# A change to a kernel

A Trainium2 kernel in raw Bass. Each change is traced through the code before it is run; then its result is given, and at the end why.

## The inputs

From the reference program:

~~~python
kernel_name = 'mk_seq_preln_d2_jaxref_r8_95cc84'
~~~

The reference program's inputs, by name, type and shape:

~~~text
L0_attn_X_embed: float32 [8, 512, 128]
L0_attn_Wq: float32 [128, 128]
L0_attn_bq: float32 [128]
L0_attn_Wk: float32 [128, 128]
L0_attn_bk: float32 [128]
L0_attn_Wv: float32 [128, 128]
L0_attn_bv: float32 [128]
L0_ffn_wqkv: float32 [2, 128, 1536]
L0_ffn_q_scale: float32 [2, 64]
L0_ffn_k_scale: float32 [2, 64]
L0_ffn_wo: float32 [2, 512, 128]
L0_ffn_ln_g: float32 [2, 128]
L0_ffn_ln_b: float32 [2, 128]
L0_ffn_w1: float32 [2, 128, 682]
L0_ffn_b1: float32 [2, 682]
L0_ffn_w2: float32 [2, 341, 128]
L0_ffn_b2: float32 [2, 128]
L1_attn_Wq: float32 [128, 128]
L1_attn_Wk: float32 [128, 128]
L1_attn_Wv: float32 [128, 128]
L1_attn_Wo: float32 [128, 128]
L1_ffn_gate_w: float32 [128, 8]
L1_ffn_w_gate: float32 [8, 128, 256]
L1_ffn_w_up: float32 [8, 128, 256]
L1_ffn_w_down: float32 [8, 256, 128]
L1_ffn_ws_gate: float32 [128, 256]
L1_ffn_ws_up: float32 [128, 256]
L1_ffn_ws_down: float32 [256, 128]
~~~

## The kernel

This version passes the check below. Parts that the changes do not touch are left out, as marked.

~~~python
from contextlib import ExitStack
import numpy as np
import concourse.bass as bass
from concourse import mybir
from concourse.alu_op_type import AluOpType as ALU
ACT = mybir.ActivationFunctionType
AX = mybir.AxisListType
F32 = mybir.dt.float32
BF16 = mybir.dt.bfloat16
U32 = mybir.dt.uint32
P = 128
SEQS, T = 8, 512
NT = T // P
LAYERS = 2
HEADS, DH = 8, 64
WINDOW = 64
NW = T // WINDOW
INNER = HEADS * DH
NP = INNER // P
HID = 341
HC, HT = 3, 114
CH, CD = 16, 8
RH = 8
EXPERTS, MH = 8, 256
ALL = EXPERTS + 1
SLOTS = 3
NEG = -(2.0 ** 100)
EPS = 1e-5
ROWS_QK, ROWS_ALL = 96, 128
def layer_steps(l):
    names = ["qk0", "v01", "qk1", "v23", "qk2", "qk3"] + [f"{n}{m}" for n in ("tn", "sm") for m in range(NT)] + \
        ["pt0", "pt1", "pv0", "pt2", "pv1", "pt3", "pv2", "pv3", "wo", "mean", "var", "hn", "w10", "w11", "w12", "w2"]
    return [f"{n}.{l}" for n in names]
FRONT = ["ln", "xn", "tp", "qkv", "scores", "x1", "xn2", "tp2"] + layer_steps(0) + layer_steps(1) + ["out"]
MAX_STEPS, EXP_STEPS = 6, 3
BACK = ["ln", "xn", "tp", "qkv", "parts"] + [
    f"{n}.{r}" for r in range(2) for n in
    ["pack"] + [f"max{i}" for i in range(MAX_STEPS)] + ["maxT", "mrow"] + [f"s0{i}" for i in range(EXP_STEPS)] +
    ["pv0"] + [f"s1{i}" for i in range(EXP_STEPS)] + ["pv1"]
] + ["turn", "otp", "wo", "xn2", "tp2", "route"] + [
    name for e in range(ALL) for name in [f"moe{e}"] + [f"dn{e - 1}"] * (e > 0)
] + [f"dn{ALL - 1}", "out"]
ORDER = ("BBBBFFFBFFFBFFFFFBFBBBBBBBFFFBFBBFBBBBFFFBBFFBFBFFBFBFFBFBFBBFFFBFBFFFBFBFFBFFBFBFFBFBFFBFBFBFBFBFBF"
         "FBBBFBFFBBBBFFBBFBFBFBBBFBFBFBFFF")
MAX_FILLS = [(0, [0, 1, 2, 3]), (0, [4, 5, 6, 7])] + [(1, [h, h + 1]) for h in range(0, RH, 2)] + \
    [(t, [h]) for t in (2, 3) for h in range(RH)]
EXP_FILLS = [f for a in (0, 2) for f in ([(a, 0)], [(a + 1, 0)], [(a, 1), (a, 3)], [(a + 1, 1), (a + 1, 3)],
                                         [(a, 2), (a + 1, 2)])]
def exp_places():
    out = {}
    for n, fill in enumerate(EXP_FILLS):
        at = 0
        for hd, kk in fill:
            out[(hd, kk)] = (n, at)
            at += T - kk * P
    return out
EXP_AT = exp_places()
class Half:
    def __init__(self, program):
        self.program = program
        self.step = next(program, None)
    def run(self, step):
        if self.step == step:
            self.step = next(self.program, None)
def run_alone(half, steps):
    for step in steps:
        half.run(step)
    assert half.step is None, half.step
def run_halves(engine, front, back):
    run_alone(Half(front(0)), FRONT)
    with engine.Fori(0, SEQS - 1) as t:
        halves = {"F": Half(front(t + 1)), "B": Half(back(t))}
        steps = {"F": iter(FRONT), "B": iter(BACK)}
        for half in ORDER:
            halves[half].run(next(steps[half]))
        for half in "FB":
            assert next(steps[half], None) is None and halves[half].step is None, halves[half].step
    run_alone(Half(back(SEQS - 1, last=True)), BACK)
class Signal:
    def __init__(self, nc, ctx, name, per, unit=1):
        self.sem, self.name, self.per, self.unit = ctx.enter_context(nc.semaphore(name)), name, per, unit
    def at(self, s, k):
        assert 1 <= k <= self.per, (self.name, k)
        return (s * self.per + k) * self.unit
class Chain(Signal):
    def start(self):
        self.k = 0
    def one(self):
        self.k += 1
        return 1
    def now(self, s):
        return self.at(s, self.k)
def finish(chain):
    assert chain.k == chain.per, f"{chain.name} {chain.k} != {chain.per}"
def program(nc, io, out):
    ctx = ExitStack()
    with ctx:
        def sb(name, shape, dt=F32):
            return ctx.enter_context(nc.sbuf_tensor(name, shape, dt))
        def sig(name, per, unit=1):
            return Signal(nc, ctx, name, per, unit)
        def chain(name, per):
            return Chain(nc, ctx, name, per)
# ... lines 104 to 118 left out
        cw = sb("cw", [P, 4, P])
# ... lines 120 to 127 left out
        consts = sb("consts", [P, 2])
# ... lines 129 to 141 left out
        kt = sb("kt", [P, NP, WINDOW + T])
        v = sb("v", [P, NT, INNER])
        v2 = sb("v2", [P, NT, INNER])
        small = sb("small", [P, 176])
        x2 = sb("x2", [P, NT, P])
        axt = qt[:, 0, :]
        aqt, akt = qt[:, 1, :], qt[:, 2, :]
# ... lines 149 to 153 left out
        qk = work1[:, :].rearrange("p (a b) -> p a b", a=NT)
        part = [work2[:, 1024 * i:1024 * (i + 1)] for i in range(2)]
        sq = [work2[:, 2048 + 1024 * i:3072 + 1024 * i] for i in range(2)]
        ss = small[:, 16:80].rearrange("p (a b) -> p a b", a=NT)
        rn = small[:, 80:144].rearrange("p (a b) -> p a b", a=NT)
        pr = work1[:, :].rearrange("p (m a c b) -> p m a c b", m=NT, a=2, b=P)
        pt = work2[:, :].rearrange("p (m a c b) -> p m a c b", m=NT, a=2, b=P)
        pmax = small[:, 144:176].rearrange("p (m b) -> p m b", m=NT)
        pbias = sb("pbias", [P, NT, HEADS])
        psum_ = sb("psums", [P, NT, HEADS])
        prec = sb("prec", [P, NT, HEADS])
        hg = work1[0:HT, 0:HC * T].rearrange("p (a b) -> p a b", a=HC)
        gel = [work1[0:HT, HC * T + i * T:HC * T + (i + 1) * T] for i in range(2)]
        dc, dsq, drs = (work1[:, (5 + i) * T:(6 + i) * T] for i in range(3))
# ... lines 168 to 174 left out
        brs = sb("brs", [P, 2, NT])
        bxt = sb("bxt", [P, T])
        x3 = sb("x3", [P, NT, P])
        pq = sb("pq", [P, RH, T], BF16)
        pk = sb("pk", [P, RH, T], BF16)
        va = sb("va", [P, NT, CH, 32])
        ctmp = sb("ctmp", [P, 4, T])
        big = sb("big", [P, 10, T])
        cmax = sb("cmax", [P, 2, RH, NT])
        mrow = sb("mrow", [RH * NT, 3, P], BF16)
        mrem = sb("mrem", [RH * NT, 2, P])
        outb = x3
        qkf, qkr = ctmp[:, 0:2, :], ctmp[:, 2:4, :]
        oc = ctmp
        parts = big[:, 0:3, :].bitcast(BF16).rearrange("p a (b c) -> p a b c", b=2)
        on = bxn
        ont = bxt
        crec = sb("crec", [P, CH])
# ... lines 193 to 198 left out
        fpair = [ctx.enter_context(nc.psum_tensor(f"ps{2 * i}", [P, 2, T], F32))[:, :, :] for i in range(2)]
        fb = [fpair[i // 2][:, i % 2, :] for i in range(4)]
        bb = [ctx.enter_context(nc.psum_tensor(f"ps{i}", [P, T], F32))[:, :] for i in range(4, 8)]
        scr = nc.dram_tensor("scr_parts", [3, 2, CH, CD, T], BF16).ap()
        scrm = nc.dram_tensor("scr_max", [3, RH * NT, P], BF16).ap()
        loaded = ctx.enter_context(nc.semaphore("constants_loaded"))
        ready_v = ctx.enter_context(nc.semaphore("vector_constants_ready"))
        ready_p = ctx.enter_context(nc.semaphore("gpsimd_constants_ready"))
        x3_free = ctx.enter_context(nc.semaphore("x3_free"))
# ... lines 208 to 212 left out
        l_v = sig("l_v_evacuated", LAYERS * 4)
        l_sq, l_rq, l_ss = sig("l_squares", LAYERS * 8), sig("l_q_products", LAYERS * 4), sig("l_square_sums", LAYERS * 4)
        l_rot, l_add = sig("l_rotary_products", LAYERS * 4), sig("l_rotary_sum", LAYERS * 4)
        l_ssc, l_rn, l_kn = sig("l_norms_guarded", LAYERS * 4), sig("l_inverse_norms", LAYERS * 4), sig("l_k_normalised", LAYERS * 4)
        l_v2 = sig("l_v_shifted", LAYERS * 2, 16)
        l_tq, l_tk = sig("l_q_turned", LAYERS * 4), sig("l_k_turned", LAYERS * 4)
        l_qt, l_kt = sig("l_qt", LAYERS * 4), sig("l_kt", LAYERS * 4)
# ... lines 220 to 222 left out
        l_pv, l_ot = sig("l_pv", LAYERS * 8), sig("l_ot", LAYERS * 4)
        l_wo, l_h1 = sig("l_wo", LAYERS), sig("l_h1", LAYERS)
        l_mean, l_dc, l_dsq, l_var = sig("l_mean", LAYERS), sig("l_centred", LAYERS), sig("l_centred_sq", LAYERS), sig("l_var", LAYERS)
        l_ve = sig("l_var_guarded", LAYERS)
        l_drs, l_dn, l_hn = sig("l_rstd", LAYERS), sig("l_dn", LAYERS), sig("l_hn", LAYERS)
        l_g, l_a, l_gelu, l_hg = sig("l_g", LAYERS * 3), sig("l_a", LAYERS * 3), sig("l_gelu", LAYERS * 3), sig("l_hg", LAYERS * 3)
        l_w2, l_h2 = sig("l_w2", LAYERS), sig("l_h2", LAYERS)
        f_ft, f_x2 = sig("f_out_turned", 1), sig("f_x2", 1)
        fv, fp = chain("front_vector", 6 + 4 * LAYERS), chain("front_gpsimd", 2)
        b_stats, b_rstd, b_xn, b_tp, b_xt = (sig(n, 2) for n in ("b_stats", "b_rstd", "b_xn", "b_turned", "b_xt"))
        c_qkv, c_qkf, c_v = sig("c_qkv", 3), sig("c_qkf", 2), sig("c_v", 1)
        c_parts, c_saved = sig("c_parts", 1), sig("c_parts_saved", 1, 16)
        c_packed = sig("c_packed", 2 * 18, 16)
        c_s1, c_m = sig("c_max_scores", 2 * 22), sig("c_row_max", 2 * 22)
        c_mt, c_mr = sig("c_max_turned", 2), sig("c_max_parts", 2)
        c_msaved, c_mpacked = sig("c_max_saved", 2, 16), sig("c_max_packed", 2, 16)
        c_s2, c_e = sig("c_scores", 4 * 10), sig("c_exp", 4 * 10)
# ... lines 240 to 246 left out
        bv, bp = chain("back_vector", 30), chain("back_gpsimd", 2)
# ... lines 248 to 257 left out
        def _(pe):
# ... lines 259 to 261 left out
            def mm(o, a, b, start=True, stop=True):
                return nc.tensor.matmul(o, a, b, start=start, stop=stop, skip_group_check=True)
            def turn_tiles(bank, src):
                for tt in range(NT):
                    i = nc.tensor.transpose(bank[:, tt * P:(tt + 1) * P], src(tt), ident[:, :])
                return i
# ... lines 268 to 287 left out
                    def project_qk(m):
                        for j in (1, 0):
                            mm(fb[2 * (m % 2) + j], hs[:, m * P:(m + 1) * P],
                               wqkv[:, l, j * INNER:(j + 1) * INNER]).then_inc(l_qk.sem, 1)
                    def project_v(m, bank):
                        mm(fb[bank], hs[:, m * P:(m + 1) * P], wqkv[:, l, 2 * INNER:3 * INNER]).then_inc(l_vp.sem, 1)
# ... lines 294 to 346 left out
                    def turn_probs(m):
                        pe.wait_ge(l_pn.sem, l_pn.at(s, 4 * l + m + 1))
                        for a in range(2):
                            turn_tiles(fb[2 * min(m, 1) + a], lambda c: pr[:, m, a, c, :]).then_inc(l_pt.sem, 1)
# ... lines 351 to 415 left out
            def back(s, last=False):
# ... lines 417 to 420 left out
                pe.wait_ge(b_xt.sem, b_xt.at(s, 1))
                mm(bb[1], cw[:, 0, :], bxt[:, :]).then_inc(c_qkv.sem, 1)
                mm(bb[2], cw[:, 1, :], bxt[:, :]).then_inc(c_qkv.sem, 1)
                for tt in range(NT):
                    i = mm(bb[3][:, tt * P:(tt + 1) * P], bxt[:, tt * P:(tt + 1) * P], cw[:, 2, :])
                i.then_inc(c_qkv.sem, 1)
                for r in range(2):
                    for n, (t, heads) in enumerate(MAX_FILLS):
                        if n % 4 == 0:
                            yield f"max{n // 4}.{r}"
                        if n == 0:
                            pe.wait_ge(c_packed.sem, c_packed.at(s, 18 * (r + 1)))
                            if r == 0:
                                pe.wait_ge(c_qkf.sem, c_qkf.at(s, 2))
                                pe.wait_ge(c_v.sem, c_v.at(s, 1))
# ... lines 436 to 439 left out
                            pe.wait_ge(c_m.sem, c_m.at(s, 22 * r + n - 3))
                        for j, hd in enumerate(heads):
                            at, cols = j * (t + 1) * P, (t + 1) * P
                            mm(bb[n % 4][:, at:at + cols], pq[0:ROWS_QK, hd, t * P:(t + 1) * P], pk[0:ROWS_QK, hd, 0:cols],
                               stop=False)
                            i = mm(bb[n % 4][:, at + t * P:at + cols], identb[:, :], causal_qk, start=False)
                        i.then_inc(c_s1.sem, 1)
# ... lines 447 to 450 left out
                    def scores(g, n):
                        k = 10 * (2 * r + g) + n
                        if n == 0 and g == 0:
                            pe.wait_ge(c_mr.sem, c_mr.at(s, r + 1))
                            pe.wait_ge(c_mpacked.sem, c_mpacked.at(s, r + 1))
                        if k % 20 >= 3:
                            pe.wait_ge(c_e.sem, c_e.at(s, k - 2))
                        bank = bb[k % 20 % 3]
                        at = 0
                        for hd, kk in EXP_FILLS[n]:
                            hh = 4 * g + hd
                            cols = T - kk * P
                            mm(bank[:, at:at + cols], pk[:, hh, kk * P:(kk + 1) * P], pq[:, hh, kk * P:T], stop=False)
                            i = mm(bank[:, at:at + P], identb[:, :], causal_kq, start=False)
                            at += cols
                        i.then_inc(c_s2.sem, 1)
                    for g in range(2):
                        for n in range(len(EXP_FILLS)):
# ... lines 469 to 505 left out
                def down(e):
                    pe.wait_ge(m_hid.sem, m_hid.at(s, 2 * e + 2))
                    if e == 0:
                        pe.wait_ge(r_m.sem, r_m.at(s, 1))
                    else:
                        pe.wait_ge(m_sum.sem, m_sum.at(s, e))
                    for tt in range(NT):
                        for c in range(2):
                            i = mm(bb[3][:, tt * P:(tt + 1) * P], hid[e % 2][:, c, tt * P:(tt + 1) * P],
                                   mw[:, e % SLOTS, 2 * MH + c * P:2 * MH + (c + 1) * P], start=(c == 0), stop=(c == 1))
                    i.then_inc(m_d.sem, 1)
# ... lines 517 to 534 left out
        def _(act):
            def front(s):
# ... lines 537 to 553 left out
                for l in range(LAYERS):
                    def squares(m):
                        act.wait_ge(l_qk.sem, l_qk.at(s, 8 * l + 2 * m + 1))
                        if m >= 2:
                            act.wait_ge(l_ss.sem, l_ss.at(s, 4 * l + m - 1))
                        nc.scalar.activation(sq[m % 2][:, INNER:2 * INNER], fb[2 * (m % 2) + 1], ACT.Square).then_inc(l_sq.sem, 1)
                        act.wait_ge(l_rq.sem, l_rq.at(s, 4 * l + m + 1))
                        nc.scalar.activation(sq[m % 2][:, 0:INNER], fb[2 * (m % 2)], ACT.Square).then_inc(l_sq.sem, 1)
                    def keep_v(m, bank):
                        act.wait_ge(l_vp.sem, l_vp.at(s, 4 * l + m + 1))
                        nc.scalar.copy(v[:, m, :], fb[bank][:, :]).then_inc(l_v.sem, 1)
# ... lines 565 to 593 left out
                    def keep_turned(m):
                        act.wait_ge(l_pt.sem, l_pt.at(s, 8 * l + 2 * m + 2))
                        nc.scalar.copy(pt[:, m, 1, :, :].rearrange("p a b -> p (a b)"), fb[2 * min(m, 1) + 1][:, :]).then_inc(l_pta.sem, 1)
                    def keep_out(m):
                        act.wait_ge(l_pv.sem, l_pv.at(s, 8 * l + 2 * m + 2))
                        nc.scalar.copy(qt[:, :, m * P:(m + 1) * P],
                                       fb[m % 2][:, :].rearrange("p (a b) -> p a b", b=P)).then_inc(l_ot.sem, 1)
# ... lines 601 to 618 left out
                    nc.scalar.activation(dsq, dc, ACT.Square).then_inc(l_dsq.sem, 1)
                    yield f"var.{l}"
                    act.wait_ge(l_var.sem, l_var.at(s, l + 1))
                    nc.scalar.activation(drs, fb[2][:, :], ACT.Identity, bias=consts[:, 0:1]).then_inc(l_ve.sem, 1)
                    yield f"hn.{l}"
                    act.wait_ge(l_dn.sem, l_dn.at(s, l + 1))
                    nc.scalar.activation(hn, dc, ACT.Identity, bias=lnb[:, l:l + 1], scale=lng[:, l:l + 1]).then_inc(l_hn.sem, 1)
                    for c in range(HC):
                        yield f"w1{c}.{l}"
# ... lines 628 to 630 left out
                        nc.scalar.activation(gel[c % 2], fb[2 * c % 4][0:HT, :], ACT.Gelu,
                                                              bias=b1[:, l, 1, c:c + 1]).then_inc(l_gelu.sem, 1)
            def back(s, last=False):
                yield "tp"
                act.wait_ge(b_tp.sem, b_tp.at(s, 1))
                nc.scalar.copy(bxt[:, :], bb[0][:, :]).then_inc(b_xt.sem, 1)
                yield "qkv"
                act.wait_ge(c_qkv.sem, c_qkv.at(s, 1))
                nc.scalar.activation(qkf[:, 0, :], bb[1][:, :], ACT.Copy, scale=float(CD) ** -0.5).then_inc(c_qkf.sem, 1)
                act.wait_ge(c_qkv.sem, c_qkv.at(s, 2))
                nc.scalar.copy(qkf[:, 1, :], bb[2][:, :]).then_inc(c_qkf.sem, 1)
                for r in range(2):
                    for g in range(2):
                        gg = 2 * r + g
                        for n in range(len(EXP_FILLS)):
                            if n % 4 == 0:
                                yield f"s{g}{n // 4}.{r}"
                            if n == 0 and gg:
                                act.wait_ge(c_pv.sem, c_pv.at(s, gg))
                            k = 10 * gg + n
                            act.wait_ge(c_s2.sem, c_s2.at(s, k + 1))
                            nc.scalar.activation(big[:, n, :], bb[k % 20 % 3][:, :], ACT.Exp).then_inc(c_e.sem, 1)
                        yield f"pv{g}.{r}"
                        act.wait_ge(c_pv.sem, c_pv.at(s, gg + 1))
                        nc.scalar.copy(oc[:, gg, :], bb[3][:, :]).then_inc(c_oc.sem, 1)
                yield "otp"
                act.wait_ge(c_ont.sem, c_ont.at(s, 1))
                nc.scalar.copy(ont[:, :], bb[0][:, :]).then_inc(c_onx.sem, 1)
                yield "tp2"
                act.wait_ge(b_tp.sem, b_tp.at(s, 2))
                nc.scalar.copy(bxt[:, :], bb[2][:, :]).then_inc(b_xt.sem, 1)
                yield "route"
                act.wait_ge(r_m.sem, r_m.at(s, 1))
                nc.scalar.activation(rt[:, 1, :, :], rt[:, 0, :, :], ACT.Exp).then_inc(r_e.sem, 1)
                for e in range(ALL):
                    yield f"moe{e}"
                    for c in range(2):
                        n = 4 * e + 2 * c
                        act.wait_ge(m_g.sem, m_g.at(s, 2 * e + c + 1))
                        if e >= 2:
                            act.wait_ge(m_hid.sem, m_hid.at(s, 2 * e - 3 + c))
                        elif e == 0 and c == 0:
                            act.wait_ge(c_pv.sem, c_pv.at(s, 4))
                        nc.scalar.activation(silu[e % 2][:, c, :], bb[n % 3][:, :], ACT.Silu).then_inc(m_silu.sem, 1)
            run_halves(act, front, back)
        @block.vector
        def _(dve):
# ... lines 678 to 688 left out
            cp(maskb[:, :], maskf)
            cp(identb[:, :], ident[:, :])
            nc.vector.memset(consts[:, 0:1], EPS)
            nc.vector.memset(consts[:, 1:2], -0.5).then_inc(ready_v, 1)
            dve.wait_ge(ready_v, 1)
            dve.wait_ge(ready_p, 2)
            def moments(s, k, src, st, mv, stats, order):
                for tt in range(NT):
                    i = nc.vector.bn_stats(st[:, tt, :], src[:, tt, :])
                i.then_inc(order.sem, order.one())
                dve.wait_ge(order.sem, order.now(s))
                nc.vector.memset(pause[:, :], 0.0)
                for tt in range(NT):
                    i = nc.vector.bn_aggr(mv[:, tt, :], st[:, tt, :])
                i.then_inc(stats.sem, 1)
                dve.wait_ge(stats.sem, stats.at(s, k))
            def normalise(s, k, src, xn, mv, rs, rstd, out_sig):
                dve.wait_ge(rstd.sem, rstd.at(s, k))
                for tt in range(NT):
                    i = ts(xn[:, tt, :], src[:, tt, :], mv[:, tt, 0:1], rs[:, 1, tt:tt + 1], ALU.subtract, ALU.mult)
                i.then_inc(out_sig.sem, 1)
            def front(s):
# ... lines 711 to 741 left out
                for l in range(LAYERS):
                    def rotary(m):
                        for j in range(2):
                            if j == 0:
                                dve.wait_ge(l_qk.sem, l_qk.at(s, 8 * l + 2 * m + 2))
                            else:
                                dve.wait_ge(l_sq.sem, l_sq.at(s, 8 * l + 2 * m + 1))
                            if j == 0 and m >= 2:
                                dve.wait_ge(l_add.sem, l_add.at(s, 4 * l + m - 1))
                            q4 = fb[2 * (m % 2) + j].rearrange("p (a z c) -> p a z c", z=2, c=32)
                            p4 = part[m % 2][:, j * INNER:(j + 1) * INNER].rearrange("p (a z c) -> p a z c", z=2, c=32)
                            t4 = sinT[:, l, m, j, :].rearrange("p (z c) -> p z c", z=2)
                            tt_(p4, q4[:, :, ::-1, :], t4.unsqueeze(1).broadcast_to([P, HEADS, 2, 32]), ALU.mult)
                            tt_(qk[:, m, j * INNER:(j + 1) * INNER].rearrange("p (a c) -> p a c", c=DH),
                                fb[2 * (m % 2) + j].rearrange("p (a c) -> p a c", c=DH),
                                cosT[:, l, m, j, :].unsqueeze(1).broadcast_to([P, HEADS, DH]),
                                ALU.mult).then_inc((l_rot if j else l_rq).sem, 1)
                    def square_sums(m):
                        dve.wait_ge(l_sq.sem, l_sq.at(s, 8 * l + 2 * m + 2))
                        nc.vector.tensor_reduce(ss[:, m, :], sq[m % 2].rearrange("p (a b) -> p a b", b=DH), AX.X, ALU.add).then_inc(l_ss.sem, 1)
                        dve.wait_ge(l_ss.sem, l_ss.at(s, 4 * l + m + 1))
                        ts(ss[:, m, :], ss[:, m, :], 1e-24, None, ALU.max).then_inc(l_ssc.sem, 1)
                    for m in range(NT):
                        yield f"qk{m}.{l}"
                        rotary(m)
# ... lines 767 to 772 left out
                    def reciprocals(m):
                        dve.wait_ge(l_exp.sem, l_exp.at(s, 4 * l + m + 1))
                        nc.vector.reciprocal(prec[:, m, :], psum_[:, m, :]).then_inc(l_rec.sem, 1)
# ... lines 776 to 786 left out
                    def keep_turned(m):
                        dve.wait_ge(l_pt.sem, l_pt.at(s, 8 * l + 2 * m + 1))
                        cp(pt[:, m, 0, :, :].rearrange("p a b -> p (a b)"), fb[2 * min(m, 1)][:, :]).then_inc(l_ptv.sem, 1)
# ... lines 790 to 825 left out
            def back(s, last=False):
# ... lines 827 to 831 left out
                normalise(s, 1, x2, bxn, bmv, brs, b_rstd, b_xn)
                yield "parts"
                dve.wait_ge(c_qkf.sem, c_qkf.at(s, 2))
                cp(parts[:, 0, :, :], qkf).then_inc(bv.sem, bv.one())
                dve.wait_ge(bv.sem, bv.now(s))
                tt_(qkr, qkf, parts[:, 0, :, :], ALU.subtract).then_inc(bv.sem, bv.one())
                dve.wait_ge(bv.sem, bv.now(s))
                cp(parts[:, 1, :, :], qkr).then_inc(bv.sem, bv.one())
                dve.wait_ge(bv.sem, bv.now(s))
                tt_(parts[:, 2, :, :], qkr, parts[:, 1, :, :], ALU.subtract).then_inc(c_parts.sem, 1)
                dve.wait_ge(c_qkv.sem, c_qkv.at(s, 3))
                cp(va[:, :, :, 0:CD], bb[3][:, :].rearrange("p (a b c) -> p a b c", a=NT, c=CD)).then_inc(c_v.sem, 1)
                for r in range(2):
                    for n, (t, heads) in enumerate(MAX_FILLS):
# ... lines 846 to 921 left out
                def add_expert(e):
                    dve.wait_ge(m_d.sem, m_d.at(s, e + 1))
                    if e:
                        dve.wait_ge(m_sum.sem, m_sum.at(s, e))
                    if e == EXPERTS:
                        tt_(outb[:, :, :], bb[3][:, :].rearrange("p (a b) -> p a b", a=NT), outb[:, :, :], ALU.add).then_inc(m_sum.sem, 1)
                        return
                    for tt in range(NT):
                        i = stt(out=outb[:, tt, :], in0=bb[3][:, tt * P:(tt + 1) * P], scalar=gate[:, tt, e:e + 1],
                                in1=outb[:, tt, :], op0=ALU.mult, op1=ALU.add)
                    i.then_inc(m_sum.sem, 1)
# ... lines 933 to 949 left out
        def _(pool):
# ... lines 951 to 953 left out
            nc.gpsimd.memset(va[:, :, :, CD + 1:32], 0.0)
            nc.gpsimd.memset(va[:, :, :, CD:CD + 1], 1.0)
            nc.gpsimd.memset(mean_w[:, :], 1.0 / P)
            nc.gpsimd.memset(pq[:, :, :], 0.0)
            nc.gpsimd.memset(pk[:, :, :], 0.0).then_inc(ready_p, 1)
            pool.wait_ge(ready_p, 1)
            nc.gpsimd.memset(pk[96:99, :, :], 1.0).then_inc(ready_p, 1)
            def with_constant(out, x, k, op):
                return nc.gpsimd.tensor_tensor(out, x, consts[:, k:k + 1].broadcast_to([x.shape[0], x.shape[1]]), op)
            def inverse_root(out, x):
                return with_constant(out, x, 1, ALU.pow)
            def rstd(s, k, stats, mv, rs, order, done):
                pool.wait_ge(stats.sem, stats.at(s, k))
                with_constant(rs[:, 0, :], mv[:, :, 1], 0, ALU.add).then_inc(order.sem, order.one())
                pool.wait_ge(order.sem, order.now(s))
                inverse_root(rs[:, 1, :], rs[:, 0, :]).then_inc(done.sem, 1)
            def front(s):
                fp.start()
# ... lines 972 to 975 left out
                for l in range(LAYERS):
                    def rotary_sum(m):
                        pool.wait_ge(l_rot.sem, l_rot.at(s, 4 * l + m + 1))
                        nc.gpsimd.tensor_tensor(qk[:, m, :], qk[:, m, :], part[m % 2], ALU.add).then_inc(l_add.sem, 1)
                    def inverse_norms(m):
                        pool.wait_ge(l_ssc.sem, l_ssc.at(s, 4 * l + m + 1))
                        inverse_root(rn[:, m, :], ss[:, m, :]).then_inc(l_rn.sem, 1)
                    def normalise_k(m):
                        pool.wait_ge(l_add.sem, l_add.at(s, 4 * l + m + 1))
                        pool.wait_ge(l_rn.sem, l_rn.at(s, 4 * l + m + 1))
                        k3 = qk[:, m, INNER:2 * INNER].rearrange("p (a b) -> p a b", b=DH)
                        nc.gpsimd.tensor_tensor(k3, k3, rn[:, m, HEADS:2 * HEADS].unsqueeze(2).broadcast_to([P, HEADS, DH]),
                                                ALU.mult).then_inc(l_kn.sem, 1)
                    for m in range(NT):
                        yield f"qk{m}.{l}"
                        rotary_sum(m)
                        if m:
                            normalise_k(m - 1)
                        inverse_norms(m)
                    yield f"tn0.{l}"
                    normalise_k(3)
                    def normalise_probs(m):
                        pool.wait_ge(l_rec.sem, l_rec.at(s, 4 * l + m + 1))
                        p3 = pr[:, m, :, :, :].rearrange("p a c b -> p (a c) b")
                        nc.gpsimd.tensor_tensor(p3, p3, prec[:, m, :].unsqueeze(2).broadcast_to([P, HEADS, P]), ALU.mult).then_inc(l_pn.sem, 1)
                    for m in range(1, NT):
                        yield f"sm{m}.{l}"
                        normalise_probs(m - 1)
                    yield f"pt1.{l}"
                    normalise_probs(3)
                    yield f"var.{l}"
                    pool.wait_ge(l_ve.sem, l_ve.at(s, l + 1))
                    inverse_root(drs, drs).then_inc(l_drs.sem, 1)
                finish(fp)
            def back(s, last=False):
                bp.start()
                yield "ln"
                rstd(s, 1, b_stats, bmv, brs, bp, b_rstd)
                yield "wo"
                rstd(s, 2, b_stats, bmv, brs, bp, b_rstd)
                finish(bp)
            run_halves(pool, front, back)
        @block.sync
        def _(sp):
# ... lines 1020 to 1022 left out
            def front(s):
                yield "ln"
                if not isinstance(s, int) or s:
                    sp.wait_ge(a_x1.sem, a_x1.at(s - 1, 1))
                sp.dma_start(xin[:, :, :], io["x"][bass.ds(s, 1), :, :].rearrange("o (a p) e -> p (o a) e", p=P)).then_inc(s_x.sem, 16)
                for l in range(LAYERS):
                    yield f"v23.{l}"
                    sp.wait_ge(l_v.sem, l_v.at(s, 4 * l + 4))
                    sp.dma_start(v2[64:128, :, :], v[0:64, :, :]).then_inc(l_v2.sem, 16)
                    sp.dma_start(v2[0:64, 1:NT, :], v[64:128, 0:NT - 1, :]).then_inc(l_v2.sem, 16)
            def load_expert(e):
                sp.dma_start(mw[:, e % SLOTS, :], io["experts"][e, :, :]).then_inc(s_mw[e % SLOTS].sem, 16)
            for e in range(SLOTS):
                load_expert(e)
            def back(s, last=False):
                yield "parts"
                sp.wait_ge(c_parts.sem, c_parts.at(s, 1))
                sp.dma_start(scr.rearrange("k j h d t -> (h d) k j t"), parts).then_inc(c_saved.sem, 16)
                for r in range(2):
                    yield f"pack.{r}"
                    sp.wait_ge(c_saved.sem, c_saved.at(s, 1))
                    if r:
                        sp.wait_ge(c_s2.sem, c_s2.at(s, 20))
                    hs_ = slice(r * RH, (r + 1) * RH)
                    for b in range(9):
                        for j, dst, k in ((0, pq, b // 3), (1, pk, b % 3)):
                            sp.dma_start(dst[CD * b:CD * (b + 1), :, :],
                                                            scr[k, j, hs_, :, :].rearrange("h d t -> d h t")).then_inc(c_packed.sem, 16)
                    yield f"mrow.{r}"
                    sp.wait_ge(c_mr.sem, c_mr.at(s, r + 1))
                    sp.dma_start(scrm.rearrange("k a b -> a k b"), mrow[:, :, :]).then_inc(c_msaved.sem, 16)
                    sp.wait_ge(c_msaved.sem, c_msaved.at(s, r + 1))
                    sp.dma_start(pq[96:99, :, :], scrm.rearrange("k (a c) b -> k a (c b)", a=RH)).then_inc(c_mpacked.sem, 16)
                for e in range(1, ALL):
                    yield f"dn{e - 1}"
                    sp.wait_ge(m_d.sem, m_d.at(s, e))
                    if e + SLOTS - 1 < ALL or not last:
                        load_expert((e - 1 + SLOTS) % ALL)
                yield f"dn{ALL - 1}"
                if not last:
                    sp.wait_ge(m_d.sem, m_d.at(s, ALL))
                    load_expert(SLOTS - 1)
                sp.wait_ge(m_sum.sem, m_sum.at(s, ALL))
                sp.dma_start(out[bass.ds(s, 1), :, :].rearrange("o (a p) e -> p (o a) e", p=P), outb[:, :, :]).then_inc(x3_free, 16)
            run_halves(sp, front, back)
# ... lines 1068 to 1075 left out
    scale = np.concatenate([base.astype(np.float64)[None, :] ** power[:, None]] * 2, -1)
# ... lines 1077 to 1082 left out
def masks():
    i, j = np.arange(P)[:, None] % WINDOW, np.arange(P)[None, :]
    keep = np.where(j < WINDOW, i <= j, j - WINDOW <= i)
    first = keep & ((np.arange(P)[:, None] >= WINDOW) | (j >= WINDOW))
    q, k = np.arange(P)[:, None], np.arange(P)[None, :]
    kept = np.concatenate([first] * 4 + [keep] * 4 + [k <= q, q <= k], 1)
    return np.where(kept, 0.0, NEG).astype(np.float32)
def kernel(**inputs):
# ... lines 1091 to 1096 left out
    gate = np.concatenate([a["L1_ffn_w_gate"], a["L1_ffn_ws_gate"][None]])
    up = np.concatenate([a["L1_ffn_w_up"], a["L1_ffn_ws_up"][None]])
    down = np.concatenate([a["L1_ffn_w_down"], a["L1_ffn_ws_down"][None]])
    arrays = {
        "x": a["L0_attn_X_embed"],
        "aw": np.stack([a["L0_attn_W" + n].T for n in "qkv"], 1),
        "ab": np.stack([a["L0_attn_b" + n] for n in "qkv"], 1),
# ... lines 1104 to 1110 left out
        "ln_g": a["L0_ffn_ln_g"].T,
        "ln_b": a["L0_ffn_ln_b"].T,
        "qk_scale": np.stack([a["L0_ffn_q_scale"], a["L0_ffn_k_scale"]], 1),
        "cw": np.stack([a["L1_attn_W" + n].T for n in "qkvo"], 1),
        "gate_w": a["L1_ffn_gate_w"],
        "experts": np.concatenate([gate, up, down.reshape(ALL, 2, P, P).transpose(0, 2, 1, 3).reshape(ALL, P, MH)], 2),
        "ident": np.eye(P, dtype=np.float32),
# ... lines 1118 to 1123 left out
    io = {k: nc.dram_tensor(f"in_{k}", x.shape, mybir.dt.from_np(x.dtype), kind="ExternalInput").ap() for k, x in arrays.items()}
    out = nc.dram_tensor("out", (SEQS, T, P), F32, kind="ExternalOutput").ap()
# ... lines 1126 to 1129 left out
~~~

## The check

Each version is built for the chip and then run in the instruction-level simulator with its race detector on. The run must end, and the outputs must be finite and agree with the reference within bounds. A version can fail by a data race, a semaphore race, a deadlock, NaN or inf, wrong values, a read of memory that it has not written, or a refusal by the build. The simulator fills memory that was never written with NaN and refuses most reads of bytes that still belong to an earlier tile.

## Change 1, to the kernel above

~~~diff
--- before.py
+++ after.py
@@ -28,20 +28,20 @@
 EPS = 1e-5
 ROWS_QK, ROWS_ALL = 96, 128
 def layer_steps(l):
-    names = ["qk0", "v01", "qk1", "v23", "qk2", "qk3"] + [f"{n}{m}" for n in ("tn", "sm") for m in range(NT)] + \
+    names = ["qk0", "v01", "qk1", "v23", "qk2", "qk3"] + [f"{n}{m}" for n in ("tn", "iq", "sm") for m in range(NT)] + \
         ["pt0", "pt1", "pv0", "pt2", "pv1", "pt3", "pv2", "pv3", "wo", "mean", "var", "hn", "w10", "w11", "w12", "w2"]
     return [f"{n}.{l}" for n in names]
 FRONT = ["ln", "xn", "tp", "qkv", "scores", "x1", "xn2", "tp2"] + layer_steps(0) + layer_steps(1) + ["out"]
 MAX_STEPS, EXP_STEPS = 6, 3
 BACK = ["ln", "xn", "tp", "qkv", "parts"] + [
     f"{n}.{r}" for r in range(2) for n in
-    ["pack"] + [f"max{i}" for i in range(MAX_STEPS)] + ["maxT", "mrow"] + [f"s0{i}" for i in range(EXP_STEPS)] +
+    [f"max{i}" for i in range(MAX_STEPS)] + ["maxT", "mrow"] + [f"s0{i}" for i in range(EXP_STEPS)] +
     ["pv0"] + [f"s1{i}" for i in range(EXP_STEPS)] + ["pv1"]
 ] + ["turn", "otp", "wo", "xn2", "tp2", "route"] + [
     name for e in range(ALL) for name in [f"moe{e}"] + [f"dn{e - 1}"] * (e > 0)
 ] + [f"dn{ALL - 1}", "out"]
-ORDER = ("BBBBFFFBFFFBFFFFFBFBBBBBBBFFFBFBBFBBBBFFFBBFFBFBFFBFBFFBFBFBBFFFBFBFFFBFBFFBFFBFBFFBFBFFBFBFBFBFBFBF"
-         "FBBBFBFFBBBBFFBBFBFBFBBBFBFBFBFFF")
+ORDER = ("BFFBFBFBFBFFBFBFBFBFFBFBFBFBFFBFBFBFBFFBFBFBFBFFBFBFBFBFFBFBFBFBFFBFBFBFBFBFFBFBFBFBFFBFBFBFBFFBFBFB"
+         "FBFFBFBFBFBFFBFBFBFBFFBFBFBFBFFBFBFBFBF")
 MAX_FILLS = [(0, [0, 1, 2, 3]), (0, [4, 5, 6, 7])] + [(1, [h, h + 1]) for h in range(0, RH, 2)] + \
     [(t, [h]) for t in (2, 3) for h in range(RH)]
 EXP_FILLS = [f for a in (0, 2) for f in ([(a, 0)], [(a + 1, 0)], [(a, 1), (a, 3)], [(a + 1, 1), (a + 1, 3)],
@@ -142,7 +142,7 @@
         kt = sb("kt", [P, NP, WINDOW + T])
         v = sb("v", [P, NT, INNER])
         v2 = sb("v2", [P, NT, INNER])
-        small = sb("small", [P, 176])
+        small = sb("small", [P, 304])
         x2 = sb("x2", [P, NT, P])
         axt = qt[:, 0, :]
         aqt, akt = qt[:, 1, :], qt[:, 2, :]
@@ -154,11 +154,12 @@
         qk = work1[:, :].rearrange("p (a b) -> p a b", a=NT)
         part = [work2[:, 1024 * i:1024 * (i + 1)] for i in range(2)]
         sq = [work2[:, 2048 + 1024 * i:3072 + 1024 * i] for i in range(2)]
-        ss = small[:, 16:80].rearrange("p (a b) -> p a b", a=NT)
-        rn = small[:, 80:144].rearrange("p (a b) -> p a b", a=NT)
+        ss = small[:, 16:144].rearrange("p (a b c) -> p a b c", a=NT, c=2)
+        rn = small[:, 144:208].rearrange("p (a b) -> p a b", a=NT)
+        ssg = small[:, 240:304].rearrange("p (a b) -> p a b", a=NT)
         pr = work1[:, :].rearrange("p (m a c b) -> p m a c b", m=NT, a=2, b=P)
         pt = work2[:, :].rearrange("p (m a c b) -> p m a c b", m=NT, a=2, b=P)
-        pmax = small[:, 144:176].rearrange("p (m b) -> p m b", m=NT)
+        pmax = small[:, 208:240].rearrange("p (m b) -> p m b", m=NT)
         pbias = sb("pbias", [P, NT, HEADS])
         psum_ = sb("psums", [P, NT, HEADS])
         prec = sb("prec", [P, NT, HEADS])
@@ -175,8 +176,8 @@
         brs = sb("brs", [P, 2, NT])
         bxt = sb("bxt", [P, T])
         x3 = sb("x3", [P, NT, P])
-        pq = sb("pq", [P, RH, T], BF16)
-        pk = sb("pk", [P, RH, T], BF16)
+        pq = [sb(f"pq{r}", [P, RH, T], BF16) for r in range(2)]
+        pk = [sb(f"pk{r}", [P, RH, T], BF16) for r in range(2)]
         va = sb("va", [P, NT, CH, 32])
         ctmp = sb("ctmp", [P, 4, T])
         big = sb("big", [P, 10, T])
@@ -186,7 +187,7 @@
         outb = x3
         qkf, qkr = ctmp[:, 0:2, :], ctmp[:, 2:4, :]
         oc = ctmp
-        parts = big[:, 0:3, :].bitcast(BF16).rearrange("p a (b c) -> p a b c", b=2)
+        parts = big[:, 0:3, :].bitcast(BF16).rearrange("p a (b c) -> p (a b) c", b=2).rearrange("p (j k) c -> p j k c", j=2)
         on = bxn
         ont = bxt
         crec = sb("crec", [P, CH])
@@ -199,7 +200,7 @@
         fpair = [ctx.enter_context(nc.psum_tensor(f"ps{2 * i}", [P, 2, T], F32))[:, :, :] for i in range(2)]
         fb = [fpair[i // 2][:, i % 2, :] for i in range(4)]
         bb = [ctx.enter_context(nc.psum_tensor(f"ps{i}", [P, T], F32))[:, :] for i in range(4, 8)]
-        scr = nc.dram_tensor("scr_parts", [3, 2, CH, CD, T], BF16).ap()
+        scr = nc.dram_tensor("scr_parts", [2, 3, CD, CH, T], BF16).ap()
         scrm = nc.dram_tensor("scr_max", [3, RH * NT, P], BF16).ap()
         loaded = ctx.enter_context(nc.semaphore("constants_loaded"))
         ready_v = ctx.enter_context(nc.semaphore("vector_constants_ready"))
@@ -213,7 +214,8 @@
         l_v = sig("l_v_evacuated", LAYERS * 4)
         l_sq, l_rq, l_ss = sig("l_squares", LAYERS * 8), sig("l_q_products", LAYERS * 4), sig("l_square_sums", LAYERS * 4)
         l_rot, l_add = sig("l_rotary_products", LAYERS * 4), sig("l_rotary_sum", LAYERS * 4)
-        l_ssc, l_rn, l_kn = sig("l_norms_guarded", LAYERS * 4), sig("l_inverse_norms", LAYERS * 4), sig("l_k_normalised", LAYERS * 4)
+        l_ssc, l_rk = sig("l_norms_guarded", LAYERS * 4), sig("l_inverse_k_norms", LAYERS * 4)
+        l_rn, l_kn = sig("l_inverse_q_norms", LAYERS * 4), sig("l_k_normalised", LAYERS * 4)
         l_v2 = sig("l_v_shifted", LAYERS * 2, 16)
         l_tq, l_tk = sig("l_q_turned", LAYERS * 4), sig("l_k_turned", LAYERS * 4)
         l_qt, l_kt = sig("l_qt", LAYERS * 4), sig("l_kt", LAYERS * 4)
@@ -223,7 +225,7 @@
         l_pv, l_ot = sig("l_pv", LAYERS * 8), sig("l_ot", LAYERS * 4)
         l_wo, l_h1 = sig("l_wo", LAYERS), sig("l_h1", LAYERS)
         l_mean, l_dc, l_dsq, l_var = sig("l_mean", LAYERS), sig("l_centred", LAYERS), sig("l_centred_sq", LAYERS), sig("l_var", LAYERS)
-        l_ve = sig("l_var_guarded", LAYERS)
+        l_ve = sig("l_var_log", LAYERS)
         l_drs, l_dn, l_hn = sig("l_rstd", LAYERS), sig("l_dn", LAYERS), sig("l_hn", LAYERS)
         l_g, l_a, l_gelu, l_hg = sig("l_g", LAYERS * 3), sig("l_a", LAYERS * 3), sig("l_gelu", LAYERS * 3), sig("l_hg", LAYERS * 3)
         l_w2, l_h2 = sig("l_w2", LAYERS), sig("l_h2", LAYERS)
@@ -232,7 +234,7 @@
         b_stats, b_rstd, b_xn, b_tp, b_xt = (sig(n, 2) for n in ("b_stats", "b_rstd", "b_xn", "b_turned", "b_xt"))
         c_qkv, c_qkf, c_v = sig("c_qkv", 3), sig("c_qkf", 2), sig("c_v", 1)
         c_parts, c_saved = sig("c_parts", 1), sig("c_parts_saved", 1, 16)
-        c_packed = sig("c_packed", 2 * 18, 16)
+        c_packed = sig("c_packed", 2 * 12, 16)
         c_s1, c_m = sig("c_max_scores", 2 * 22), sig("c_row_max", 2 * 22)
         c_mt, c_mr = sig("c_max_turned", 2), sig("c_max_parts", 2)
         c_msaved, c_mpacked = sig("c_max_saved", 2, 16), sig("c_max_packed", 2, 16)
@@ -429,7 +431,7 @@
                         if n % 4 == 0:
                             yield f"max{n // 4}.{r}"
                         if n == 0:
-                            pe.wait_ge(c_packed.sem, c_packed.at(s, 18 * (r + 1)))
+                            pe.wait_ge(c_packed.sem, c_packed.at(s, 12 * (r + 1)))
                             if r == 0:
                                 pe.wait_ge(c_qkf.sem, c_qkf.at(s, 2))
                                 pe.wait_ge(c_v.sem, c_v.at(s, 1))
@@ -440,7 +442,7 @@
                             pe.wait_ge(c_m.sem, c_m.at(s, 22 * r + n - 3))
                         for j, hd in enumerate(heads):
                             at, cols = j * (t + 1) * P, (t + 1) * P
-                            mm(bb[n % 4][:, at:at + cols], pq[0:ROWS_QK, hd, t * P:(t + 1) * P], pk[0:ROWS_QK, hd, 0:cols],
+                            mm(bb[n % 4][:, at:at + cols], pq[r][0:ROWS_QK, hd, t * P:(t + 1) * P], pk[r][0:ROWS_QK, hd, 0:cols],
                                stop=False)
                             i = mm(bb[n % 4][:, at + t * P:at + cols], identb[:, :], causal_qk, start=False)
                         i.then_inc(c_s1.sem, 1)
@@ -460,7 +462,7 @@
                         for hd, kk in EXP_FILLS[n]:
                             hh = 4 * g + hd
                             cols = T - kk * P
-                            mm(bank[:, at:at + cols], pk[:, hh, kk * P:(kk + 1) * P], pq[:, hh, kk * P:T], stop=False)
+                            mm(bank[:, at:at + cols], pk[r][:, hh, kk * P:(kk + 1) * P], pq[r][:, hh, kk * P:T], stop=False)
                             i = mm(bank[:, at:at + P], identb[:, :], causal_kq, start=False)
                             at += cols
                         i.then_inc(c_s2.sem, 1)
@@ -619,7 +621,9 @@
                     nc.scalar.activation(dsq, dc, ACT.Square).then_inc(l_dsq.sem, 1)
                     yield f"var.{l}"
                     act.wait_ge(l_var.sem, l_var.at(s, l + 1))
-                    nc.scalar.activation(drs, fb[2][:, :], ACT.Identity, bias=consts[:, 0:1]).then_inc(l_ve.sem, 1)
+                    nc.scalar.activation(drs, fb[2][:, :], ACT.Ln, bias=consts[:, 0:1]).then_inc(l_ve.sem, 1)
+                    act.wait_ge(l_ve.sem, l_ve.at(s, l + 1))
+                    nc.scalar.activation(drs, drs, ACT.Exp, scale=-0.5).then_inc(l_drs.sem, 1)
                     yield f"hn.{l}"
                     act.wait_ge(l_dn.sem, l_dn.at(s, l + 1))
                     nc.scalar.activation(hn, dc, ACT.Identity, bias=lnb[:, l:l + 1], scale=lng[:, l:l + 1]).then_inc(l_hn.sem, 1)
@@ -689,6 +693,7 @@
             cp(maskb[:, :], maskf)
             cp(identb[:, :], ident[:, :])
             nc.vector.memset(consts[:, 0:1], EPS)
+            nc.vector.memset(ss[:, :, :, :], 1e-24)
             nc.vector.memset(consts[:, 1:2], -0.5).then_inc(ready_v, 1)
             dve.wait_ge(ready_v, 1)
             dve.wait_ge(ready_p, 2)
@@ -758,9 +763,9 @@
                                 ALU.mult).then_inc((l_rot if j else l_rq).sem, 1)
                     def square_sums(m):
                         dve.wait_ge(l_sq.sem, l_sq.at(s, 8 * l + 2 * m + 2))
-                        nc.vector.tensor_reduce(ss[:, m, :], sq[m % 2].rearrange("p (a b) -> p a b", b=DH), AX.X, ALU.add).then_inc(l_ss.sem, 1)
+                        nc.vector.tensor_reduce(ss[:, m, :, 0], sq[m % 2].rearrange("p (a b) -> p a b", b=DH), AX.X, ALU.add).then_inc(l_ss.sem, 1)
                         dve.wait_ge(l_ss.sem, l_ss.at(s, 4 * l + m + 1))
-                        ts(ss[:, m, :], ss[:, m, :], 1e-24, None, ALU.max).then_inc(l_ssc.sem, 1)
+                        nc.vector.tensor_reduce(ssg[:, m, :], ss[:, m, :, :], AX.X, ALU.max).then_inc(l_ssc.sem, 1)
                     for m in range(NT):
                         yield f"qk{m}.{l}"
                         rotary(m)
@@ -832,13 +837,13 @@
                 normalise(s, 1, x2, bxn, bmv, brs, b_rstd, b_xn)
                 yield "parts"
                 dve.wait_ge(c_qkf.sem, c_qkf.at(s, 2))
-                cp(parts[:, 0, :, :], qkf).then_inc(bv.sem, bv.one())
-                dve.wait_ge(bv.sem, bv.now(s))
-                tt_(qkr, qkf, parts[:, 0, :, :], ALU.subtract).then_inc(bv.sem, bv.one())
-                dve.wait_ge(bv.sem, bv.now(s))
-                cp(parts[:, 1, :, :], qkr).then_inc(bv.sem, bv.one())
-                dve.wait_ge(bv.sem, bv.now(s))
-                tt_(parts[:, 2, :, :], qkr, parts[:, 1, :, :], ALU.subtract).then_inc(c_parts.sem, 1)
+                cp(parts[:, :, 0, :], qkf).then_inc(bv.sem, bv.one())
+                dve.wait_ge(bv.sem, bv.now(s))
+                tt_(qkr, qkf, parts[:, :, 0, :], ALU.subtract).then_inc(bv.sem, bv.one())
+                dve.wait_ge(bv.sem, bv.now(s))
+                cp(parts[:, :, 1, :], qkr).then_inc(bv.sem, bv.one())
+                dve.wait_ge(bv.sem, bv.now(s))
+                tt_(parts[:, :, 2, :], qkr, parts[:, :, 1, :], ALU.subtract).then_inc(c_parts.sem, 1)
                 dve.wait_ge(c_qkv.sem, c_qkv.at(s, 3))
                 cp(va[:, :, :, 0:CD], bb[3][:, :].rearrange("p (a b c) -> p a b c", a=NT, c=CD)).then_inc(c_v.sem, 1)
                 for r in range(2):
@@ -954,10 +959,14 @@
             nc.gpsimd.memset(va[:, :, :, CD + 1:32], 0.0)
             nc.gpsimd.memset(va[:, :, :, CD:CD + 1], 1.0)
             nc.gpsimd.memset(mean_w[:, :], 1.0 / P)
-            nc.gpsimd.memset(pq[:, :, :], 0.0)
-            nc.gpsimd.memset(pk[:, :, :], 0.0).then_inc(ready_p, 1)
+            for r in range(2):
+                nc.gpsimd.memset(pq[r][:, :, :], 0.0)
+                i = nc.gpsimd.memset(pk[r][:, :, :], 0.0)
+            i.then_inc(ready_p, 1)
             pool.wait_ge(ready_p, 1)
-            nc.gpsimd.memset(pk[96:99, :, :], 1.0).then_inc(ready_p, 1)
+            for r in range(2):
+                i = nc.gpsimd.memset(pk[r][96:99, :, :], 1.0)
+            i.then_inc(ready_p, 1)
             def with_constant(out, x, k, op):
                 return nc.gpsimd.tensor_tensor(out, x, consts[:, k:k + 1].broadcast_to([x.shape[0], x.shape[1]]), op)
             def inverse_root(out, x):
@@ -977,12 +986,13 @@
                     def rotary_sum(m):
                         pool.wait_ge(l_rot.sem, l_rot.at(s, 4 * l + m + 1))
                         nc.gpsimd.tensor_tensor(qk[:, m, :], qk[:, m, :], part[m % 2], ALU.add).then_inc(l_add.sem, 1)
-                    def inverse_norms(m):
+                    def inverse_norms(m, j, done):
                         pool.wait_ge(l_ssc.sem, l_ssc.at(s, 4 * l + m + 1))
-                        inverse_root(rn[:, m, :], ss[:, m, :]).then_inc(l_rn.sem, 1)
+                        heads = slice(j * HEADS, (j + 1) * HEADS)
+                        inverse_root(rn[:, m, heads], ssg[:, m, heads]).then_inc(done.sem, 1)
                     def normalise_k(m):
                         pool.wait_ge(l_add.sem, l_add.at(s, 4 * l + m + 1))
-                        pool.wait_ge(l_rn.sem, l_rn.at(s, 4 * l + m + 1))
+                        pool.wait_ge(l_rk.sem, l_rk.at(s, 4 * l + m + 1))
                         k3 = qk[:, m, INNER:2 * INNER].rearrange("p (a b) -> p a b", b=DH)
                         nc.gpsimd.tensor_tensor(k3, k3, rn[:, m, HEADS:2 * HEADS].unsqueeze(2).broadcast_to([P, HEADS, DH]),
                                                 ALU.mult).then_inc(l_kn.sem, 1)
@@ -991,9 +1001,12 @@
                         rotary_sum(m)
                         if m:
                             normalise_k(m - 1)
-                        inverse_norms(m)
+                        inverse_norms(m, 1, l_rk)
                     yield f"tn0.{l}"
                     normalise_k(3)
+                    for m in range(NT):
+                        yield f"iq{m}.{l}"
+                        inverse_norms(m, 0, l_rn)
                     def normalise_probs(m):
                         pool.wait_ge(l_rec.sem, l_rec.at(s, 4 * l + m + 1))
                         p3 = pr[:, m, :, :, :].rearrange("p a c b -> p (a c) b")
@@ -1003,9 +1016,6 @@
                         normalise_probs(m - 1)
                     yield f"pt1.{l}"
                     normalise_probs(3)
-                    yield f"var.{l}"
-                    pool.wait_ge(l_ve.sem, l_ve.at(s, l + 1))
-                    inverse_root(drs, drs).then_inc(l_drs.sem, 1)
                 finish(fp)
             def back(s, last=False):
                 bp.start()
@@ -1037,22 +1047,21 @@
             def back(s, last=False):
                 yield "parts"
                 sp.wait_ge(c_parts.sem, c_parts.at(s, 1))
-                sp.dma_start(scr.rearrange("k j h d t -> (h d) k j t"), parts).then_inc(c_saved.sem, 16)
+                sp.dma_start(scr.rearrange("j k d h t -> (d h) j k t"), parts).then_inc(c_saved.sem, 16)
+                sp.wait_ge(c_saved.sem, c_saved.at(s, 1))
                 for r in range(2):
-                    yield f"pack.{r}"
-                    sp.wait_ge(c_saved.sem, c_saved.at(s, 1))
-                    if r:
-                        sp.wait_ge(c_s2.sem, c_s2.at(s, 20))
-                    hs_ = slice(r * RH, (r + 1) * RH)
+                    heads = slice(r * RH, (r + 1) * RH)
+                    for b in range(3):
+                        sp.dma_start(pk[r][3 * CD * b:3 * CD * (b + 1), :, :],
+                                     scr[1, :, :, heads, :].rearrange("k d h t -> (k d) h t")).then_inc(c_packed.sem, 16)
                     for b in range(9):
-                        for j, dst, k in ((0, pq, b // 3), (1, pk, b % 3)):
-                            sp.dma_start(dst[CD * b:CD * (b + 1), :, :],
-                                                            scr[k, j, hs_, :, :].rearrange("h d t -> d h t")).then_inc(c_packed.sem, 16)
+                        sp.dma_start(pq[r][CD * b:CD * (b + 1), :, :], scr[0, b // 3, :, heads, :]).then_inc(c_packed.sem, 16)
+                for r in range(2):
                     yield f"mrow.{r}"
                     sp.wait_ge(c_mr.sem, c_mr.at(s, r + 1))
                     sp.dma_start(scrm.rearrange("k a b -> a k b"), mrow[:, :, :]).then_inc(c_msaved.sem, 16)
                     sp.wait_ge(c_msaved.sem, c_msaved.at(s, r + 1))
-                    sp.dma_start(pq[96:99, :, :], scrm.rearrange("k (a c) b -> k a (c b)", a=RH)).then_inc(c_mpacked.sem, 16)
+                    sp.dma_start(pq[r][96:99, :, :], scrm.rearrange("k (a c) b -> k a (c b)", a=RH)).then_inc(c_mpacked.sem, 16)
                 for e in range(1, ALL):
                     yield f"dn{e - 1}"
                     sp.wait_ge(m_d.sem, m_d.at(s, e))
@@ -1097,6 +1106,7 @@
     gate = np.concatenate([a["L1_ffn_w_gate"], a["L1_ffn_ws_gate"][None]])
     up = np.concatenate([a["L1_ffn_w_up"], a["L1_ffn_ws_up"][None]])
     down = np.concatenate([a["L1_ffn_w_down"], a["L1_ffn_ws_down"][None]])
+    by_dim = lambda w: w.reshape(P, CH, CD).transpose(0, 2, 1).reshape(P, P)
     arrays = {
         "x": a["L0_attn_X_embed"],
         "aw": np.stack([a["L0_attn_W" + n].T for n in "qkv"], 1),
@@ -1111,7 +1121,7 @@
         "ln_g": a["L0_ffn_ln_g"].T,
         "ln_b": a["L0_ffn_ln_b"].T,
         "qk_scale": np.stack([a["L0_ffn_q_scale"], a["L0_ffn_k_scale"]], 1),
-        "cw": np.stack([a["L1_attn_W" + n].T for n in "qkvo"], 1),
+        "cw": np.stack([by_dim(a["L1_attn_W" + n].T) for n in "qk"] + [a["L1_attn_W" + n].T for n in "vo"], 1),
         "gate_w": a["L1_ffn_gate_w"],
         "experts": np.concatenate([gate, up, down.reshape(ALL, 2, P, P).transpose(0, 2, 1, 3).reshape(ALL, P, MH)], 2),
         "ident": np.eye(P, dtype=np.float32),
~~~

### Trace

1. The hunks in order.
   - `layer_steps`: adds `iq0..iq3` per layer. `BACK` drops `pack.r`. `ORDER` is rewritten.
   - `small` grows from 176 to 304 columns. `ss` gains a last axis of 2, `rn` and `pmax` move, and `ssg` is new.
   - `pq` and `pk` become lists of two buffers. `parts` becomes [P, j, k, T]; `scr` becomes [2, 3, CD, CH, T].
   - Semaphores: `l_rk` is new, `l_rn` becomes q-only, and `c_packed` drops from 36 to 24 per sequence. The PE waits at `12 * (r + 1)`.
   - PE max and score matmuls index `pq[r]`, `pk[r]`.
   - ACT computes `drs` with Ln, then Exp, and increments `l_drs`; Pool's `var` step is gone.
   - DVE memsets `ss`, uses a max-reduce into `ssg`, and re-indexes `parts`.
   - Pool memsets four buffers, splits `inverse_norms` and adds the `iq` steps.
   - SP packs both rounds inside `parts`, with 12 DMAs per round.
   - Host: `by_dim` permutes the q and k weights.

2. Does `ORDER` match the lists? `FRONT` is 8 + 2·(6 + 12 + 16) + 1 = 77. `BACK` is 5 + 2·16 + 6 + 17 + 2 = 62. The first string splits into `BFFBFBFBFB` (5 B, 5 F), six `FFBFBFBFB` (24 B, 30 F), `FFBFBFBFBFB` (5 B, 6 F), two more `FFBFBFBFB` (8 B, 10 F) and `FFBFBFB` (3 B, 4 F): 45 B, 55 F. The second is `FB`, four `FFBFBFBFB`, `F`: 17 B, 22 F. The totals are 62 B and 77 F, so the first part of the assertion in `run_halves` holds: both lists are used up.

3. Do the `small` regions collide? `ss` is 16:144, which is 4·16·2 = 128. `rn` is 144:208, `pmax` 208:240, `ssg` 240:304. They are disjoint. The odd slots of `ss` get 1e-24 from `memset(ss[:, :, :, :], 1e-24)` before the first reduce, and `ss[:, m, :, 0]` never rewrites them. The max-reduce over the pair gives max(sum, 1e-24), the old value, after `dve.wait_ge(l_ss.sem, ...)`. The guard is unchanged.

4. The norms split. `inverse_norms(m, 1, l_rk)` writes columns 8:16 of `rn`, and `normalise_k` waits `l_rk` and reads `rn[:, m, HEADS:2 * HEADS]`. The q half is written in `iq0..iq3`, with four `l_rn` increments per layer, matching `LAYERS * 4`. The reader of the q half lies in omitted lines and is not judged. `ssg` comes from `l_ssc`, which both halves wait for.

5. The variance path. ACT writes `drs` by Ln with bias `consts[:, 0:1]`, waits on its own `l_ve`, then Exp with scale −0.5. This gives (var + eps)^(−1/2), finite because eps is positive. `l_drs` still gets one increment per layer. Pool's removed step takes its `l_ve` wait with it. PSUM `fb[2]` is read by ACT as before.

6. Layout of the parts. `by_dim` sends column h·8 + d to d·16 + h. The save maps `(d h)` partitions to `scr[j, k, d, h, t]`, consistent with that. For `pk`, `(k d)` has 24 rows: row 24b + 8k + d holds part k, the old `b % 3`. For `pq`, rows 8b..8b+7 hold part `b // 3`. Rows 0..71 are filled, 72..95 keep the zeros of the four memsets, and 96..98 of `pk[r]` get 1.0 after `ready_p` reaches 1. Values agree when all copies have landed. V's weights keep their order.

7. `parts` view: three rows of 1024 bf16 become six rows of 512, then j = 2 and k = 3; it fits the same bytes of `big`. The DVE chain still writes part 0, the remainder, part 1 and part 2 with a wait between each.

8. Space: `pq` and `pk` add 2·8·512·2 bytes = 16 KiB per partition and `small` adds 512 B. Several allocations are in omitted lines, so the total cannot be formed.

9. Reuse across sequences: can SP overwrite `pq[1]` while sequence s reads it? SP first waits `c_parts` for s+1, which follows `c_qkf` and then `c_qkv` for s+1. The PE issues those projections after the scores of s, and the TensorE page says matmuls complete in program order. That chain closes the hazard.

10. The packing counter. SP now does `sp.wait_ge(c_saved.sem, ...)` once and then, for r = 0 and r = 1 with no wait between, issues 3 `pk[r]` DMAs and 9 `pq[r]` DMAs, each `.then_inc(c_packed.sem, 16)`. At s = 0, round 0 contributes 12·16 = 192 and round 1 another 192, all possibly in flight together. The PE's first `max0.0` wait is `c_packed.at(0, 12)` = 192. Must those 192 come from round 0?

11. The old code kept the rounds apart: round 1's issue came after `sp.wait_ge(c_s2.sem, c_s2.at(s, 20))`, which follows the PE's wait for all 18 of round 0. That wait and the `pack.r` steps are removed. Buffer reuse no longer needs them, but the counter did.

12. Could issue order on SP's queue stand in? The Trainium skill's DMA page states that completion is not FIFO per issuing engine, and that with two DMAs in flight on one semaphore a threshold can pass through the later one's early increments. These transfers also differ in shape: `pk` has 24 partitions, so k is at most 12, and `pq` has 8, so k is at most 8. By the same page the sequencer posts the remaining 16 − k immediately. For `pq` that is at least 8 of 16 before data lands. At issue, round 1's nine `pq` DMAs alone give at least 72 early counts, and its three `pk` DMAs at least 12 more.

13. So 192 can be reached with round-0 rows still in flight, and `mm(..., pq[r][0:ROWS_QK, ...], pk[r][0:ROWS_QK, ...])` would read them early. The same holds for s in the middle, (24s + 12)·16, and for the last s. The second wait, (24s + 24)·16, counts every increment so far and is sound.

14. Remaining places: `c_saved` and `c_mpacked` each have one DMA per threshold with a wait between. The `scr` rewrite at s+1 follows the PE's full 24-count wait of s.

15. Weighing: the fault met first is the `c_packed` wait of round 0, which different DMAs' increments can satisfy on every sequence. It is structural and does not need an unlucky schedule for a race detector to see it. The early `pq`/`pk` read is its data-side consequence. Space is the remaining unknown. The forecast is that the check reports a semaphore race on `c_packed`.

Verdict before the run: it fails with a semaphore race (chance of passing: 10 in 100).

### Result

The version failed with a semaphore race.

~~~text
SemaphoreRace: PE (I-716) waits for semaphore $174 c_packed >= 192, which can be met by SP (I-5718) (incremented it to 16), SP (I-5719) (incremented it to 32), SP (I-5720) (incremented it to 48), SP (I-5721) (incremented it to 64), SP (I-5722) (incremented it to 80), SP (I-5723) (incremented it to 96), SP (I-5724) (incremented it to 112), SP (I-5725) (incremented it to 128), SP (I-5726) (incremented it to 144), SP (I-5727) (incremented it to 160), SP (I-5728) (incremented it to 176), SP (I-5729) (incremented it to 192) and also by SP (I-5723) (incremented it to 96), SP (I-5724) (incremented it to 112), SP (I-5725) (incremented it to 128), SP (I-5726) (incremented it to 144), SP (I-5727) (incremented it to 160), SP (I-5728) (incremented it to 176), SP (I-5729) (incremented it to 192), SP (I-5730) (incremented it to 208), SP (I-5731) (incremented it to 224), SP (I-5732) (incremented it to 
~~~

## Trying a fix

Steps 10 to 13 found this fault. PE (I-716) is the round-0 wait for `c_packed` >= 192, which SP I-5718 to I-5729 should meet; the message's second set adds round 1's I-5730 onwards, then is cut. Each round needs its own semaphore, so both rounds may stay in flight.

~~~diff
--- before.py
+++ after.py
@@ -235,5 +235,5 @@
         c_qkv, c_qkf, c_v = sig("c_qkv", 3), sig("c_qkf", 2), sig("c_v", 1)
         c_parts, c_saved = sig("c_parts", 1), sig("c_parts_saved", 1, 16)
-        c_packed = sig("c_packed", 2 * 12, 16)
+        c_packed = [sig(f"c_packed{r}", 12, 16) for r in range(2)]
         c_s1, c_m = sig("c_max_scores", 2 * 22), sig("c_row_max", 2 * 22)
         c_mt, c_mr = sig("c_max_turned", 2), sig("c_max_parts", 2)
@@ -432,5 +432,5 @@
                             yield f"max{n // 4}.{r}"
                         if n == 0:
-                            pe.wait_ge(c_packed.sem, c_packed.at(s, 12 * (r + 1)))
+                            pe.wait_ge(c_packed[r].sem, c_packed[r].at(s, 12))
                             if r == 0:
                                 pe.wait_ge(c_qkf.sem, c_qkf.at(s, 2))
@@ -1054,7 +1054,7 @@
                     for b in range(3):
                         sp.dma_start(pk[r][3 * CD * b:3 * CD * (b + 1), :, :],
-                                     scr[1, :, :, heads, :].rearrange("k d h t -> (k d) h t")).then_inc(c_packed.sem, 16)
+                                     scr[1, :, :, heads, :].rearrange("k d h t -> (k d) h t")).then_inc(c_packed[r].sem, 16)
                     for b in range(9):
-                        sp.dma_start(pq[r][CD * b:CD * (b + 1), :, :], scr[0, b // 3, :, heads, :]).then_inc(c_packed.sem, 16)
+                        sp.dma_start(pq[r][CD * b:CD * (b + 1), :, :], scr[0, b // 3, :, heads, :]).then_inc(c_packed[r].sem, 16)
                 for r in range(2):
                     yield f"mrow.{r}"
~~~

Each semaphore gains 12 * 16 = 192 per sequence and the PE waits for 192 * (s + 1), so every increment so far is counted. Those of s + 1 follow `c_parts` of s + 1, hence the PE's waits of s. One more semaphore is used; the message's $174 suggests room below 256. A left-out use of `c_packed`, or a second fault in the new `ORDER` or the norm split, remains the larger risk, so a pass is likely but not certain. Chance of passing: 83 in 100.

The patched version passed the check.

The run confirms that one semaphore per round removes the race; the patched version was not run on a chip. The patch cures the fault: the PE's wait for round `r` now needs all twelve increments of that round. It adds no order between the rounds and gives up only one more semaphore. The forecast's worries about a left-out use of `c_packed`, `ORDER` and the norm split did not show in this check, but no run tested those hunks alone.

## Why change 1 failed

The rule, which the message and the Trainium skill's DMA page bear out, is that a wait cannot tell which DMAs raised its semaphore when an increment that it did not count is ordered neither after the wait nor after the increments that it counted. The message's second set shows this: it starts at I-5723, so it leaves out round 0's I-5718 to I-5722 and takes round 1's increments instead. Before the change one semaphore served both rounds too, but `sp.wait_ge(c_s2.sem, c_s2.at(s, 20))` held round 1 until the PE had waited for all 18 packing DMAs of round 0.

A chip would be exposed too: completion is not FIFO per issuing engine, so round 0's matmuls could read unlanded rows. Not run on a chip.

The trace in hindsight. The forecast was right. The deciding steps, 10 to 13, hold. Recounting step 12: with k at most 12 for 24 partitions and at most 8 for 8, round 1 posts at least 9·8 + 3·4 = 84 early counts, as stated. Step 2's 62 B and 77 F also recount. Step 4's q-half reader and step 8's total rested on left-out lines; the patched version's pass settles both as far as the check goes.

To carry over. When a change hoists several groups of DMAs so that they are in flight together, check each wait on a shared semaphore: a threshold short of everything that can be in flight does not identify the first group, and the cure is a semaphore for each group, a wait between groups, or a wait that counts every increment so far.
